# A change to a kernel

A Trainium2 kernel in raw Bass for eight cores. Each change is traced through the code before it is run; then its result is given, and at the end why.

## The inputs

The reference program's inputs, by name, type and shape, before any split over the cores:

~~~text
L0_attn_x: float32 [8, 2048, 1024]
L0_attn_Wq: float32 [1024, 1024]
L0_attn_Wk: float32 [1024, 1024]
L0_attn_Wv: float32 [1024, 1024]
L0_attn_Wo: float32 [1024, 1024]
L0_attn_gamma: float32 [1024]
L0_attn_beta: float32 [1024]
L0_attn_Wg1: float32 [1024, 64]
L0_attn_Wg2: float32 [64, 1024]
L0_ffn_W: float32 [1024, 1024]
L0_ffn_b: float32 [1024]
L0_ffn_lora_down: float32 [4, 100]
L0_ffn_lora_up: float32 [50, 4]
L0_ffn_down_aux: float32 [100, 1024]
L0_ffn_up_aux: float32 [1024, 50]
~~~

## The kernel

This version passes the check below. Parts that the changes do not touch are left out, as marked.

~~~python
import numpy as np
import ml_dtypes
import concourse.bass as bass
import concourse.mybir as mybir
from concourse.bass_utils import run_bass_kernel_spmd
F32 = mybir.dt.float32
BF16 = mybir.dt.bfloat16
I32 = mybir.dt.int32
AF = mybir.ActivationFunctionType
ALU = mybir.AluOpType
T = 2048
E = 1024
H = 16
DH = 64
CH = 128
NCH = T // CH
NPAIR = H // 2
NTILE = T // 128
TB = 256
NB = T // TB
EPS = 1e-5
NRING = 6
WQ, WK, WV, WF, WO = range(5)
BF = np.dtype(ml_dtypes.bfloat16)
def A(ten, row0, col0, dims, rowcount=None):
    stride = ten.shape[1]
    if rowcount is None:
        rowcount = ten.shape[0] - row0
    return bass.AP(ten, row0 * stride + col0, [[stride, rowcount]] + list(dims))
def _build_slopes(n):
    def po2(m):
        start = 2.0 ** (-(2.0 ** (-(np.log2(m) - 3))))
        return [start * start ** i for i in range(m)]
    if np.log2(n).is_integer():
        return po2(n)
    closest = 2 ** int(np.floor(np.log2(n)))
    return po2(closest) + _build_slopes(2 * closest)[0::2][: n - closest]
def _consts():
    s = np.array(_build_slopes(H), dtype=np.float32)
    s = (s * np.float32(1.0 + 1e-5)).astype(np.float64)
    j = np.arange(CH, dtype=np.float64)
    diff = j[None, None, :] - j[None, :, None]
    m = np.where(diff >= 0, np.exp(-s[:, None, None] * diff), 0.0)
    maskt = np.zeros((CH, H * CH))
    for w in range(2):
        for r in range(2):
            for i in range(4):
                c0 = w * 1024 + r * 512 + i * 128
                maskt[:, c0:c0 + 128] = m[2 * (4 * w + i) + r]
    lamq = np.exp(-s[:, None] * (j + 1.0)[None, :])
    lamqb = np.zeros((128, NPAIR * CH))
    for p in range(NPAIR):
        lamqb[0:64, p * CH:(p + 1) * CH] = lamq[2 * p][None, :]
        lamqb[64:128, p * CH:(p + 1) * CH] = lamq[2 * p + 1][None, :]
    lamk = np.exp(-s[:, None] * (CH - 1.0 - j)[None, :])
    lamc = np.exp(-s * CH)
    lamcols = np.zeros((128, H + NPAIR))
    lamcols[:, 0:H] = lamk.T
    for p in range(NPAIR):
        lamcols[0:64, H + p] = lamc[2 * p]
        lamcols[64:128, H + p] = lamc[2 * p + 1]
    return dict(
        maskt=maskt.astype(BF), lamqb=lamqb.astype(BF),
        lamcols=lamcols.astype(BF).astype(np.float32), identb=np.eye(128, dtype=BF))
def block_steps(b, fill):
    g, h, t = 2 * b, 2 * b + 1, 2 * b + 4
    n = len(fill)
    at = {i: [] for i in range(-1, n)}
    at[-1] += [("t1", b + 1), ("s", g, 0)]
    if b <= 2:
        at[0] += [("nt", g - 1), ("s", g, 1)] + [("qkv", g)] * (b == 1) + [("kt", g)]
        at[1] += [("y", g - 1)]
        at[3] += [("gd", b, 0)]
        at[4] += [("gd", b, 1)]
    else:
        at[-1] += [("gd", b, 0)]
        at[0] += [("s", g, 1), ("qkv", g), ("gd", b, 1), ("kt", g)]
    at[2] += [("qkv", g)] * (b == 2) + [("sv", g), ("kvm", g), ("ost", g), ("kvd", g + 1)]
    at[5] += [("no", g)]
    at[6 if n > 12 else 7] += [("nt", g)]
    at[7] += [("s", h, 0)]
    if n > 12:
        at[8] += [("y", g)]
    if n == 20:
        at[9] += [("s", h, 1), ("qkv", h)]
        at[10] += [("kt", h)]
        at[11] += [("sv", h), ("kvm", h), ("ost", h), ("kvd", h + 1)]
        at[14] += [("no", h)]
        at[16] += [("nt", h)]
        at[18] += [("y", h)]
    elif n == 16:
        at[8] += [("s", h, 1), ("qkv", h), ("kt", h)]
        at[9] += [("sv", h), ("kvm", h), ("ost", h), ("kvd", h + 1)]
        at[11] += [("no", h)]
        at[12] += [("nt", h)]
        at[14] += [("y", h)]
    else:
        at[8] += [("s", h, 1), ("kt", h), ("y", g)]
        at[9] += [("qkv", h), ("sv", h), ("kvm", h), ("ost", h), ("kvd", h + 1)]
        at[11] += [("no", h)]
    if b + 2 < NB:
        c0, c1, m0, m1 = (1, 3, 8, 10) if n == 12 else (8, 10, 12, 14) if n == 16 else (8, 12, 12, 17)
        at[c0] += [("xc", b + 2, 0)]
        at[c1] += [("xc", b + 2, 1)]
        at[m0] += [("xb", b + 2, 0)]
        at[m1] += [("xb", b + 2, 1)]
    if b + 3 < NB:
        at[n - 8 if n > 12 else 6] += [("xst", t + 2)]
        at[n - 7 if n > 12 else 7] += [("xst", t + 3)]
        at[n - 2] += [("sb", b + 3)]
    at[n - 1] += [("qh", g + 2), ("qh", h + 2)]
    s = list(at[-1])
    for i, u in enumerate(fill):
        s.append(u)
        s += at[i]
    return s
def four(kind, b):
    return [(kind, b, u) for u in range(4)]
def both(w):
    s = []
    for k in range(4):
        s += [("st", w, k, 1), ("st", w, k + 4, 0)]
    return s + [("st", w, k, 1) for k in range(4, 8)]
def make_steps():
    s = [("ld", WQ, 0), ("ld", WQ, 1), ("ld", WQ, 2), ("xst", 0), ("xst", 1), ("xn", 0), ("xt", 0),
         ("xn", 1), ("xt", 1), ("ld", WQ, 3), ("ld", WQ, 4), ("ld", WQ, 5), ("xst", 2), ("ld", WQ, 6),
         ("ld", WQ, 7), ("xst", 3), ("xn", 2), ("xn", 3)]
    s += [("ld", WK, k) for k in range(8)] + [("small",)] + [("ld", WF, k) for k in range(8)]
    s += [("st", WQ, 0, 0), ("st", WQ, 1, 0), ("xt", 2), ("st", WQ, 2, 0), ("xt", 3), ("st", WQ, 3, 0)]
    s += both(WQ) + [("lam",)]
    s += [("st", WK, k, 0) for k in range(4)] + both(WK) + [("half",)]
    s += [("ld", WV, 0), ("ld", WV, 1), ("ld", WV, 2), ("ld", WV, 3), ("ld", WV, 4), ("xst", 4), ("xst", 5), ("xn", 4), ("xn", 5)]
    s += [("ld", WV, k) for k in range(5, 8)]
    s += [("lp",), ("lu", 0), ("lu", 1), ("st", WF, 0, 0), ("t1", 0), ("st", WF, 1, 0), ("t1", 1),
          ("st", WF, 2, 0), ("st", WF, 3, 0)]
    s += both(WF)
    for k in range(8):
        s += [("st", WV, k, 0)]
        if k in (1, 2):
            s += [("xt", k + 3)]
        if k in (3, 4):
            s += [("gd", 0, k - 3)]
        if k >= 4:
            s += [("Q", 2, k - 4)]
    s += [("ld", WO, k) for k in range(6)] + [("qh", 0), ("kvd", 0), ("qh", 1), ("ld", WO, 6),
                                              ("ld", WO, 7)]
    s += [("s", 0, 0), ("V", 1, 0), ("s", 0, 1), ("kt", 0), ("V", 1, 1), ("qkv", 0),
          ("sv", 0), ("kvm", 0), ("ost", 0), ("kvd", 1), ("V", 1, 2), ("s", 1, 0), ("V", 1, 3),
          ("s", 1, 1), ("kt", 1), ("no", 0), ("K", 2, 0), ("nt", 0), ("xst", 6), ("K", 2, 1), ("qkv", 1), ("sv", 1),
          ("kvm", 1), ("ost", 1), ("kvd", 2), ("K", 2, 2), ("y", 0), ("xst", 7), ("K", 2, 3),
          ("no", 1), ("qh", 2), ("qh", 3), ("sb", 3)]
    s += block_steps(1, four("V", 2) + four("O", 0) + four("F", 2))
    for b in range(2, NB - 3):
        s += block_steps(b, four("Q", b + 1) + four("O", b - 1) + four("F", b + 1) + four("K", b + 1)
                         + four("V", b + 1))
    for b in range(NB - 3, NB - 1):
        s += block_steps(b, four("Q", b + 1) + four("O", b - 1) + four("K", b + 1) + four("V", b + 1))
    b = NB - 1
    g, h = 2 * b, 2 * b + 1
    s += [("s", g, 0), ("F", b - 1, 0), ("s", g, 1), ("qkv", g), ("kt", g), ("F", b - 1, 1),
          ("sv", g), ("ost", g), ("gd", b, 0), ("s", h, 0), ("F", b - 1, 2), ("F", b - 1, 3),
          ("s", h, 1), ("gd", b, 1), ("kvm", g), ("O", b - 1, 0), ("no", g), ("O", b - 1, 1),
          ("qkv", h), ("sv", h), ("ost", h), ("O", b - 1, 2), ("nt", g), ("O", b - 1, 3), ("F", b, 0),
          ("y", g), ("no", h), ("F", b, 1), ("F", b, 2), ("nt", h), ("F", b, 3), ("y", h),
          ("OL", 0, 0), ("OL", 0, 1), ("OL", 1, 0), ("OL", 1, 1)]
    return s
def build():
    nc = bass.Bass("TRN2", target_bir_lowering=False)
    dx = nc.dram_tensor("x", [T, E], F32, kind="ExternalInput").ap()
    dxt = nc.dram_tensor("xt", [NB * 128, 2048], F32, kind="ExternalInput").ap()
    dws = [nc.dram_tensor(n, [E, E], F32, kind="ExternalInput").ap()
           for n in ("wq", "wk", "wv", "wt", "wo")]
    dwg1 = nc.dram_tensor("wg1", [128, 512], F32, kind="ExternalInput").ap()
    dwg2 = nc.dram_tensor("wg2", [128, 512], F32, kind="ExternalInput").ap()
    dcol = nc.dram_tensor("cols", [128, 48], F32, kind="ExternalInput").ap()
    ddaux = nc.dram_tensor("daux", [100, E + 64], F32, kind="ExternalInput").ap()
    duaux = nc.dram_tensor("uauxt", [50, E + 128], F32, kind="ExternalInput").ap()
    dmaskt = nc.dram_tensor("maskt", [128, H * CH], BF16, kind="ExternalInput").ap()
    dlamqb = nc.dram_tensor("lamqb", [128, 1024], BF16, kind="ExternalInput").ap()
    didb = nc.dram_tensor("identb", [128, 128], BF16, kind="ExternalInput").ap()
    dstat = nc.dram_tensor("stat", [T, 2], F32, kind="Internal").ap()
    dy = nc.dram_tensor("y", [NB * 128, 2048], F32, kind="ExternalOutput").ap()
    cur = 16768
    off = {}
    def mk(name, shape, dt, at=None):
        nonlocal cur
        size = shape[1] * (2 if dt == BF16 else 4)
        if at is None:
            cur = (cur + 63) // 64 * 64
            at = cur
            cur += size
        off[name] = at
        return nc.alloc_sbuf_tensor_at(name, shape, dt, offset=at)
    WS = [mk(n, [128, 8192], BF16) for n in ("WQ", "WK", "WV", "WF", "WO")]
    WG1 = mk("WG1", [128, 1024], BF16)
    WG2 = mk("WG2", [128, 512], BF16)
    RING = [mk(f"RING{i}", [128, 1024], F32) for i in range(NRING)]
    XN = [mk(f"XN{i}", [128, 1024], BF16) for i in range(2)]
    XNT = [mk(f"XNT{i}", [128, 2048], BF16) for i in range(3)]
    QT = [mk(f"QT{i}", [128, 2048], BF16) for i in range(3)]
    KT = [mk(f"KT{i}", [128, 2048], BF16) for i in range(2)]
    VO = [mk(f"VO{i}", [128, 2048], BF16) for i in range(2)]
    G = [mk(f"G{i}", [128, 2048], BF16) for i in range(2)]
    TH = mk("TH", [128, 2048], F32)
    UN = mk("UN", [128, 1024], BF16)
    YT = mk("YT", [128, 2048], BF16)
    SAB = mk("SAB", [128, 2048], BF16)
    QH = [mk(f"QH{i}", [128, 1024], BF16) for i in range(2)]
    KTM = mk("KTM", [128, 1024], BF16)
    KVS = [mk(f"KVS{i}", [128, 512], BF16) for i in range(2)]
    KVD = mk("KVD", [128, 512], BF16)
    ON = mk("ON", [128, 1024], BF16)
    SG = [mk(f"SG{i}", [128, 512], F32) for i in range(2)]
    MASKT = mk("MASKT", [128, 2048], BF16)
    LAMQB = mk("LAMQB", [128, 1024], BF16)
    LAMKB = mk("LAMKB", [128, 1024], BF16)
    LAMCB = mk("LAMCB", [128, 512], BF16)
    IDB = mk("IDB", [128, 128], BF16)
    WARM = mk("WARM", [128, 1], BF16)
    TD = [mk(f"TD{i}", [128, 512], BF16) for i in range(2)]
    U4 = mk("U4", [128, 1024], BF16)
    COLS = mk("COLS", [128, 48], F32)
    HALF = mk("HALF", [128, 16], F32)
    BSX = [mk(f"BSX{i}", [128, 12], F32) for i in range(2)]
    BSO = [mk(f"BSO{i}", [128, 12], F32) for i in range(2)]
    MVX = [mk(f"MVX{i}", [128, 2], F32) for i in range(2)]
    MVO = [mk(f"MVO{i}", [128, 2], F32) for i in range(2)]
    RSO = [mk(f"RSO{i}", [128, 2], F32) for i in range(2)]
    VEX = [mk(f"VEX{i}", [128, 1], F32) for i in range(2)]
    VEO = [mk(f"VEO{i}", [128, 1], F32) for i in range(2)]
    EXPO = mk("EXPO", [128, 1], F32)
    assert cur <= 229344, f"sbuf over budget: {cur}"
    ST = [mk(f"ST{i}", [128, 512], F32, at=off[f"XN{i}"]) for i in range(2)]
    DAUXB = mk("DAUXB", [100, 1088], BF16, at=off["YT"])
    UAUXB = mk("UAUXB", [50, 1152], BF16, at=off["SAB"])
    PR = [nc.alloc_psum_tensor(f"pr{i}", [128, 512], F32) for i in range(4)]
    PS = nc.alloc_psum_tensor("ps", [128, 1024], F32)
    PO = nc.alloc_psum_tensor("po", [128, 1024], F32)
    ABANK = [PS[:, 0:512], PS[:, 512:1024], PO[:, 0:512], PO[:, 512:1024]]
    def sem(name):
        return nc.alloc_semaphore(name)
# ... lines 242 to 251 left out
    s_expo = sem("exponent_set")
    s_xmv = sem("x_mean_var")
    s_xve = sem("x_var_eps")
    s_ove = sem("o_var_eps")
    s_xrs = sem("x_rstd")
    s_xn = sem("xn_ready")
    s_xt = sem("xn_transposed")
    s_kt = sem("k_transposed")
    s_nt = sem("o_transposed")
    s_xte = sem("xnt_stored")
    s_st = [sem(f"stat{i}_stored") for i in range(2)]
    s_sb = sem("stats_spread")
    s_xc = sem("xt_centred")
    s_xb = sem("xnt_scaled")
    s_w = {(w, k): sem(f"w{w}_{k}_loaded") for w in range(5) for k in range(8)}
    s_kv0 = sem("kv_zeroed")
    s_u = sem("unit_summed")
    s_ua = sem("unit_stored_act")
    s_ud = sem("unit_stored_dve")
    s_qh = sem("qh_scaled")
    s_s = sem("scores_summed")
    s_mk = sem("scores_masked")
    s_ktm = sem("ktm_stored")
    s_o = sem("o_summed")
    s_kvm = sem("kv_summed")
    s_kvd = sem("kv_decayed")
    s_kv = sem("kv_ready")
    s_omv = sem("o_mean_var")
    s_ors = sem("o_rstd")
    s_onm = sem("o_neg_mean_rstd")
    s_no = sem("o_normed")
    s_un = sem("o_affine")
    s_y = sem("y_ready")
    s_res = sem("residual_added")
    s_fin = sem("last_residual_added")
    STEPS = make_steps()
    LOADS = [("x", t) for t in range(6)]
    for b in range(NB):
        if b + 3 < NB:
            LOADS += [("x", 2 * b + 6), ("x", 2 * b + 7), ("n", b + 3, 0), ("n", b + 3, 1)]
        LOADS += [("r", b, 0), ("r", b, 1)]
    RPOS = {e: n for n, e in enumerate(LOADS)}
    def loaded(e):
        return s_ring[RPOS[e] % NRING], 16 * (RPOS[e] // NRING + 1)
    def slot(e):
        return RING[RPOS[e] % NRING]
    TURNS = []
    for st in STEPS:
        if st[0] in ("Q", "K", "V", "F", "O", "OL", "lp", "lu", "t1", "xt", "kt", "nt", "kvm"):
            TURNS.append(st)
        elif st[0] == "gd":
            TURNS += [st + (0,), st + (1,)]
    TURN = {u: n for n, u in enumerate(TURNS)}
    OTHER = {"xt": s_xte, "kt": s_ktm, "nt": s_un, "kvm": s_kv}
    STREAM = {}
    for st in STEPS:
        if st[0] == "st" and st[2] == 7:
            STREAM[st] = [("st", "QKVF"[st[1]], st[3], u) for u in range(4)]
    SUM, EMPTIED = {}, {}
    na, nd, nu = 0, 0, 0
    for st in STEPS:
        for u in STREAM.get(st, [st + (0,), st + (1,)] if st[0] == "gd" else [st]):
            if u[0] in OTHER:
                EMPTIED[u] = (OTHER[u[0]], u[1] + 1 + (u == ("nt", NCH - 1)))
            elif u in TURN or st in STREAM:
                nu += 1
                SUM[u] = nu
                if u[0] in ("O", "OL"):
                    nd += 1
                    EMPTIED[u] = (s_ud, nd)
                else:
                    na += 1
                    EMPTIED[u] = (s_ua, na)
    BEFORE, held = {}, [None] * 4
    for st in STEPS:
        if st[0] == "st" and st[2] == 0 and st[3] == 1:
            for u in range(4):
                v = ("st", "QKVF"[st[1]], 1, u)
                BEFORE[v], held[u] = held[u], v
        for u in [st + (0,), st + (1,)] if st[0] == "gd" else [st]:
            if u in TURN:
                BEFORE[u], held[TURN[u] % 4] = held[TURN[u] % 4], u
    def bank(u):
        return PR[TURN[u] % 4]
    def bank16(u):
        return PR[TURN[u] % 4][:].bitcast(BF16)
    def summed(u):
        return s_u, SUM[u]
    def bank_free(u):
        return EMPTIED[BEFORE[u]]
    def normalised(b):
        return (s_xte, 2 * b + 2) if b < 3 else (s_xb, 2 * (b - 2))
    def last_sum(b):
        return s_u, max(SUM[u] for u in SUM if u[0] in "QKVF" and u[1] == b or u[:1] == ("st",) and u[2] == b)
    def stored(kind, b, u):
        return EMPTIED.get((kind, b, u)) or EMPTIED[("st", kind, b, u)]
    WLOADS = [(w, k) for w in (WQ, WK, WF, WV, WO) for k in range(8)]
    def stream_bank(w, b, u):
        return PR[u][:] if b else ABANK[u]
    def sp_program(sp):
        sp.dma_start(out=IDB[:], in_=didb).then_inc(s_id, 16)
        def store(b, h):
            sp.wait_ge(s_res, 4 * b + 2 * h + 2)
            n = RPOS[("r", b, h)]
            sp.dma_start(out=dy[b * 128:(b + 1) * 128, h * 1024:(h + 1) * 1024],
                         in_=RING[n % NRING][:]).then_inc(s_out[n % NRING], 16)
        nout = [0] * NRING
        for n, e in enumerate(LOADS):
            i = n % NRING
            if n >= NRING:
                old = LOADS[n - NRING]
                if old[0] == "x":
                    sp.wait_ge(s_xn if old[1] < 6 else s_xmv, old[1] + 1)
                elif old[0] == "n":
                    sp.wait_ge(s_xb, 2 * (old[1] - 3) + old[2] + 1)
                elif old[0] == "r":
                    store(old[1], old[2])
                    nout[i] += 1
                    sp.wait_ge(s_out[i], 16 * nout[i])
            if e[0] == "x":
                if e[1] in (4, 6):
                    sp.wait_ge(s_w[{4: (WF, 2), 6: (WV, 7)}[e[1]]], 16)
                src = dx[e[1] * 128:(e[1] + 1) * 128, :]
            else:
                if e == ("r", 0, 0):
                    sp.wait_ge(s_w[(WO, 3)], 16)
                src = dxt[e[1] * 128:(e[1] + 1) * 128, e[2] * 1024:(e[2] + 1) * 1024]
            sp.dma_start(out=RING[i][:], in_=src).then_inc(s_ring[i], 16)
            if e == ("x", 3):
                sp.dma_start(out=COLS[:], in_=dcol).then_inc(s_cols, 16)
            if e == ("x", 5):
                sp.wait_ge(s_w[(WV, 4)], 16)
                for dst, src in ((LAMQB, dlamqb), (MASKT, dmaskt)):
                    sp.dma_start(out=dst[:], in_=src).then_inc(s_m, 16)
        for e in LOADS[-NRING:]:
            if e[0] == "r" and e[1] < NB - 1:
                store(e[1], e[2])
                nout[RPOS[e] % NRING] += 1
        b = NB - 1
        for c in range(2):
            for u in range(2):
                n = RPOS[("r", b, u)]
                if c == 0:
                    sp.wait_ge(s_res, 4 * b + u + 1)
                else:
                    sp.wait_ge(s_fin, u + 1)
                sp.dma_start(
                    out=bass.AP(dy.tensor, b * 128 * 2048 + u * 1024 + c * 128,
                                [[2048, 128], [256, 4], [1, 128]]),
                    in_=A(RING[n % NRING], 0, c * 128, [[256, 4], [1, 128]])).then_inc(s_last, 16)
        for i in range(NRING):
            if nout[i]:
                sp.wait_ge(s_out[i], 16 * nout[i])
        sp.wait_ge(s_last, 64)
    def dve_program(dve):
        nst = 0
        def mean_var(lo, hi, bst, mv):
            nonlocal nst
            dve.bn_stats(out=bst[:, 0:6], in_=lo)
            dve.bn_stats(out=bst[:, 6:12], in_=hi).then_inc(s_bst, 1)
            nst += 1
            dve.wait_ge(s_bst, nst)
            return dve.bn_aggr(out=mv[:], in_=bst[:])
        for st in STEPS:
            kind = st[0]
            if kind == "xst":
                t = st[1]
                src = slot(("x", t))
                dve.wait_ge(*loaded(("x", t)))
                if t >= 2:
                    dve.wait_ge(s_xmv, t - 1)
                    if t < 8:
                        dve.wait_ge(s_xn, t - 1)
                    else:
                        dve.wait_ge(s_st[t % 2], 16 * ((t - 6) // 2))
                mean_var(src[:, 0:512], src[:, 512:1024], BSX[t % 2], MVX[t % 2]).then_inc(s_xmv, 1)
            elif kind == "xn":
                t = st[1]
                dve.wait_ge(s_xrs, t + 1)
                if t >= 2:
                    dve.wait_ge(s_xt, t - 1)
                dve.tensor_scalar(out=XN[t % 2][:], in0=slot(("x", t))[:],
                                  scalar1=MVX[t % 2][:, 0:1], scalar2=MVX[t % 2][:, 1:2],
                                  op0=ALU.subtract, op1=ALU.mult).then_inc(s_xn, 1)
            elif kind == "xb":
                b, h = st[1], st[2]
                dve.wait_ge(s_xc, 2 * (b - 3) + h + 1)
                dve.wait_ge(*last_sum(b - 3))
                dve.tensor_tensor(out=A(XNT[b % 3], 0, h * 1024, [[256, 4], [1, 256]]),
                                  in0=A(slot(("n", b, h)), 0, 0, [[256, 4], [1, 256]]),
                                  in1=A(ST[b % 2], 0, 1, [[0, 4], [2, 256]]),
                                  op=ALU.mult).then_inc(s_xb, 1)
            elif kind == "ost":
                g = st[1]
                dve.wait_ge(s_o, g + 1)
                if g >= 2:
                    dve.wait_ge(s_omv, g - 1)
                    dve.wait_ge(s_onm, g - 1)
                mean_var(PO[:, 0:512], PO[:, 512:1024], BSO[g % 2], MVO[g % 2]).then_inc(s_omv, 1)
            elif kind == "half":
                dve.wait_ge(s_cols, 16)
                dve.tensor_scalar(out=HALF[:], in0=COLS[:, 8:24], scalar1=0.5, scalar2=None,
                                  op0=ALU.mult).then_inc(s_half, 1)
            elif kind == "s":
                g, w = st[1], st[2]
                if g == 0 and w == 0:
                    dve.wait_ge(s_m, 2 * 16)
                dve.wait_ge(s_s, 2 * g + w + 1)
                if g >= 1:
                    dve.wait_ge(s_o, g)
                dve.tensor_tensor(out=SAB[:, w * 1024:(w + 1) * 1024], in0=PS[:],
                                  in1=MASKT[:, w * 1024:(w + 1) * 1024],
                                  op=ALU.mult).then_inc(s_mk, 1)
            elif kind == "kt":
                g = st[1]
                dve.wait_ge(s_kt, g + 1)
                if g == 0:
                    dve.wait_ge(s_lam, 1)
                if g >= 1:
                    dve.wait_ge(s_kvm, g)
                dve.tensor_tensor(out=KTM[:], in0=bank16(st), in1=LAMKB[:],
                                  op=ALU.mult).then_inc(s_ktm, 1)
            elif kind == "kvm":
                g = st[1]
                dve.wait_ge(s_kvm, g + 1)
# ... lines 477 to 479 left out
            elif kind == "y":
# ... lines 481 to 484 left out
                if b >= 1 and c == 0:
                    dve.wait_ge(*summed(("O", b - 1, 3)))
                for i in range(2 if g == NCH - 1 else 1):
                    n = 4 if g == NCH - 1 else 8
                    if i == 1:
                        dve.wait_ge(s_un, g + 2)
# ... lines 491 to 505 left out
            elif kind == "OL":
                c, u = st[1], st[2]
                n = 4 * (NB - 1) + 2 * c + u
                dve.wait_ge(*summed(st))
                dve.wait_ge(*stored("F", NB - 1, 2 * u + 1))
                dve.wait_ge(s_res, n - 1)
                dve.tensor_tensor(out=SG[n % 2][:], in0=bank(st)[:],
                                  in1=A(G[(NB - 1) % 2], 0, u * 1024 + c * 128, [[256, 4], [1, 128]]),
                                  op=ALU.mult).then_inc(s_ud, 1)
                if c == 1:
                    dve.wait_ge(*EMPTIED[st])
                    dve.wait_ge(*loaded(("r", NB - 1, u)))
                    acc = A(slot(("r", NB - 1, u)), 0, c * 128, [[256, 4], [1, 128]])
                    dve.tensor_tensor(out=acc, in0=acc,
                                      in1=A(SG[n % 2], 0, 0, [[128, 4], [1, 128]]),
                                      op=ALU.add).then_inc(s_fin, 1)
    def act_program(act):
        act.wait_ge(s_id, 16)
        act.activation(out=WARM[:], in_=IDB[:, 0:1], func=AF.Silu)
        def ffn_out(b, u, psum, st):
            if b >= 2:
                act.wait_ge(*EMPTIED[("O", b - 2, u)])
            if b == 0 and u == 0:
                act.wait_ge(s_cols, 16)
            for i in range(2):
                oc = 2 * u + i
                ins = act.activation(out=G[b % 2][:, oc * 256:(oc + 1) * 256],
                                     in_=psum[:, i * 256:(i + 1) * 256],
                                     func=AF.Silu, bias=COLS[:, oc:oc + 1])
            ins.then_inc(s_ua, 1)
        for st in STEPS:
            kind = st[0]
            if kind == "xt":
                t = st[1]
                act.wait_ge(s_xt, t + 1)
                act.activation(out=A(XNT[t // 2 % 3], 0, t % 2 * 128, [[256, 8], [1, 128]]),
                               in_=bank16(st), func=AF.Copy).then_inc(s_xte, 1)
            elif kind == "st" and st[2] == 7:
                w, b = st[1], st[3]
                for u in range(4):
                    v = ("st", "QKVF"[w], b, u)
                    act.wait_ge(*summed(v))
                    if w == WF:
                        ffn_out(b, u, stream_bank(w, b, u), v)
                    else:
                        act.activation(out=(QT, KT, VO)[w][b][:, u * 512:(u + 1) * 512],
                                       in_=stream_bank(w, b, u), func=AF.Silu).then_inc(s_ua, 1)
# ... lines 553 to 585 left out
            elif kind in ("Q", "K"):
                b, u = st[1], st[2]
                act.wait_ge(*summed(st))
                if kind == "Q" and u == 0 and b >= 3:
                    act.wait_ge(s_qh, 2 * b - 4)
                dst = QT[b % 3] if kind == "Q" else KT[b % 2]
                act.activation(out=dst[:, u * 512:(u + 1) * 512],
                               in_=bank(st)[:], func=AF.Silu).then_inc(s_ua, 1)
# ... lines 594 to 598 left out
            elif kind == "F":
                b, u = st[1], st[2]
                act.wait_ge(*summed(st))
                ffn_out(b, u, bank(st)[:], st)
            elif kind == "no":
                g = st[1]
                act.wait_ge(s_onm, g + 1)
                if g >= 1:
                    act.wait_ge(s_nt, g)
                act.activation(out=ON[:], in_=A(PO, 0, 0, [[64, 8], [512, 2], [1, 64]]),
                               func=AF.Identity, bias=RSO[g % 2][:, 1:2],
                               scale=RSO[g % 2][:, 0:1]).then_inc(s_no, 1)
            elif kind == "nt":
                g = st[1]
                act.wait_ge(s_nt, g + 1)
# ... lines 614 to 625 left out
    def pe_program(pe):
        def transposes(st, src):
            for f in range(8):
                mm = pe.matmul(bank16(st)[:, f * 128:(f + 1) * 128], src(f), IDB[:],
                               start=(f == 0), stop=(f == 7), is_transpose=True)
            return mm
        def low_rank(b, u, bank0, bank1, last=False):
            for j in range(2):
                for r, out in ((0, bank0), (1, bank1)):
                    oc = 2 * (u + r) + j
                    mm = pe.matmul(out[:, j * 256:(j + 1) * 256],
                                   U4[64 * r:64 * r + 64, oc * 128:(oc + 1) * 128],
                                   TD[b % 2][64 * r:64 * r + 64, 256 - 256 * r:512 - 256 * r],
                                   start=(j == 0 and not last), stop=(j == 1 and last),
                                   tile_position=(64 * r, 0))
                    if j == 1 and last:
                        mm.then_inc(s_u, 1)
        for st in STEPS:
            kind = st[0]
            if kind == "xt":
                t = st[1]
                if t <= 1:
# ... lines 648 to 651 left out
                if t >= 4:
                    pe.wait_ge(*bank_free(st))
                pe.wait_ge(s_xn, t + 1)
                transposes(st, lambda f: XN[t % 2][:, f * 128:(f + 1) * 128]).then_inc(s_xt, 1)
            elif kind == "kt":
                g = st[1]
                b, c = g // 2, g % 2
                pe.wait_ge(*bank_free(st))
                pe.wait_ge(*stored("K", b, 3))
                transposes(st, lambda f: KT[b % 2][:, f * 256 + c * 128:f * 256 + (c + 1) * 128]
                           ).then_inc(s_kt, 1)
            elif kind == "nt":
                g = st[1]
                pe.wait_ge(*bank_free(st))
                pe.wait_ge(s_no, g + 1)
                transposes(st, lambda f: ON[:, f * 128:(f + 1) * 128]).then_inc(s_nt, 1)
            elif kind == "st":
                w, k, b = st[1], st[2], st[3]
                pe.wait_ge(s_w[(w, k)], 16)
                if k == 0 and w == WQ:
                    if b == 0:
                        for i in range(18):
                            pe.matmul(PO[:, 512:640], IDB[:], IDB[:], start=True, stop=True)
                    pe.wait_ge(s_xte, 2 * b + 2)
                for u in range(4):
                    if k == 0 and b == 1:
# ... lines 678 to 680 left out
                    if w == WV:
                        c, n = u // 2, u % 2
                        mm = pe.matmul(stream_bank(w, b, u),
                                       XNT[b][:, k * 256 + c * 128:k * 256 + (c + 1) * 128],
                                       WS[w][:, k * 1024 + n * 512:k * 1024 + (n + 1) * 512],
                                       start=(k == 0), stop=(k == 7))
                    else:
                        for j in range(2):
                            oc = 2 * u + j
# ... lines 690 to 725 left out
            elif kind == "gd":
# ... lines 727 to 731 left out
                for i in range(2):
                    m0 = pe.matmul(bank(u0)[:, i * 256:(i + 1) * 256],
                                   WG2[0:64, (2 * d + i) * 128:(2 * d + i + 1) * 128], TD[b % 2][0:64, 0:256],
                                   start=(i == 0), stop=(i == 1), tile_position=(0, 0))
                    m1 = pe.matmul(bank(u1)[:, i * 256:(i + 1) * 256],
                                   WG2[64:128, (2 * d + i) * 128:(2 * d + i + 1) * 128],
                                   TD[b % 2][64:128, 256:512],
                                   start=(i == 0), stop=(i == 1), tile_position=(64, 0))
                m0.then_inc(s_u, 1)
                m1.then_inc(s_u, 1)
            elif kind in ("Q", "K", "F", "O"):
                b, u = st[1], st[2]
                w = {"Q": WQ, "K": WK, "F": WF, "O": WO}[kind]
                src = YT if kind == "O" else XNT[b % 3]
                pe.wait_ge(*bank_free(st))
                if kind == "F" and u % 2 == 0:
# ... lines 748 to 777 left out
            elif kind == "OL":
                c, u = st[1], st[2]
                pe.wait_ge(*bank_free(st))
                for k in range(8):
                    if k % 4 == 0:
                        pe.wait_ge(s_y, 2 * (NB - 1) + c + 1 + c * (k // 4))
                    for j in range(4):
                        oc = 4 * u + j
# ... lines 786 to 790 left out
            elif kind == "s":
# ... lines 792 to 795 left out
                if g == 0 and w == 0:
                    pe.wait_ge(*EMPTIED[("st", "V", 0, 1)])
                else:
                    pe.wait_ge(s_mk, 2 * g + w)
                for i in range(4):
# ... lines 801 to 806 left out
                mm.then_inc(s_s, 1)
            elif kind == "qkv":
                g = st[1]
                pe.wait_ge(s_qh, g + 1)
                if g == 0:
                    pe.wait_ge(s_kv0, 1)
                    pe.wait_ge(*EMPTIED[("st", "V", 0, 3)])
                else:
                    pe.wait_ge(s_kv, g)
                    pe.wait_ge(s_no, g)
                for p in range(8):
                    for r in range(2):
                        pe.matmul(PO[:, r * 512 + p * 64:r * 512 + (p + 1) * 64],
                                  QH[g % 2][r * 64:(r + 1) * 64, p * 128:(p + 1) * 128],
                                  KVS[g % 2][r * 64:(r + 1) * 64, p * 64:(p + 1) * 64],
                                  start=(p == 0), stop=False, tile_position=(64 * r, 0))
            elif kind == "sv":
                g = st[1]
                b, c = g // 2, g % 2
# ... lines 826 to 835 left out
                mm.then_inc(s_o, 1)
            elif kind == "kvm":
                g = st[1]
                b, c = g // 2, g % 2
# ... lines 840 to 848 left out
                mm.then_inc(s_kvm, 1)
    def pool_program(pool):
        pool.memset(KVS[0][:], 0.0).then_inc(s_kv0, 1)
        pool.memset(EXPO[:], -0.5).then_inc(s_expo, 1)
        pool.wait_ge(s_expo, 1)
        for st in STEPS:
            kind = st[0]
            if kind == "ld":
                w, k = st[1], st[2]
                n = WLOADS.index((w, k))
                if n == 0:
                    pool.wait_ge(s_id, 16)
                if n >= 6:
                    pool.wait_ge(s_w[WLOADS[n - 6]], 16)
                pool.dma_start(out=WS[w][:, k * 1024:(k + 1) * 1024],
                               in_=dws[w][k * 128:(k + 1) * 128, :]).then_inc(s_w[(w, k)], 16)
            elif kind == "small":
                pool.dma_start(out=DAUXB[:], in_=ddaux).then_inc(s_c, 16)
                pool.dma_start(out=UAUXB[:], in_=duaux).then_inc(s_c, 16)
                pool.dma_start(out=WG2[:], in_=dwg2).then_inc(s_c, 16)
                pool.dma_start(out=A(WG1, 0, 0, [[128, 8], [1, 64]]),
                               in_=bass.AP(dwg1.tensor, 0, [[512, 128], [64, 8], [1, 64]])
                               ).then_inc(s_c, 16)
            elif kind == "xst":
                t = st[1]
                pool.wait_ge(s_xmv, t + 1)
                if t >= 2:
                    pool.wait_ge(s_xrs, t - 1)
                pool.tensor_scalar(out=VEX[t % 2][:], in0=MVX[t % 2][:, 1:2], scalar1=EPS,
                                   scalar2=None, op0=ALU.add).then_inc(s_xve, 1)
                pool.wait_ge(s_xve, t + 1)
                pool.tensor_tensor(out=MVX[t % 2][:, 1:2], in0=VEX[t % 2][:], in1=EXPO[:],
                                   op=ALU.pow).then_inc(s_xrs, 1)
                if t >= 6:
                    pool.wait_ge(s_xrs, t + 1)
                    pool.dma_start(out=dstat[t * 128:(t + 1) * 128, :],
                                   in_=MVX[t % 2][:]).then_inc(s_st[t % 2], 16)
            elif kind == "sb":
                b = st[1]
                for i in range(2):
                    pool.wait_ge(s_st[i], 16 * (b - 2))
                if b <= 4:
                    pool.wait_ge(s_xt, 5 + b % 2)
                else:
                    pool.wait_ge(s_xb, 2 * (b - 4))
                pool.dma_start(out=ST[b % 2][:],
                               in_=bass.AP(dstat.tensor, b * 512, [[0, 128], [1, 512]])).then_inc(s_sb, 16)
            elif kind == "xc":
                b, h = st[1], st[2]
                pool.wait_ge(s_sb, 16 * (b - 2))
                pool.wait_ge(*loaded(("n", b, h)))
                acc = A(slot(("n", b, h)), 0, 0, [[256, 4], [1, 256]])
                pool.tensor_tensor(out=acc, in0=acc, in1=A(ST[b % 2], 0, 0, [[0, 4], [2, 256]]),
                                   op=ALU.subtract).then_inc(s_xc, 1)
            elif kind == "ost":
                g = st[1]
                pool.wait_ge(s_omv, g + 1)
                if g >= 2:
                    pool.wait_ge(s_no, g - 1)
                pool.tensor_scalar(out=VEO[g % 2][:], in0=MVO[g % 2][:, 1:2], scalar1=EPS,
                                   scalar2=None, op0=ALU.add).then_inc(s_ove, 1)
                pool.wait_ge(s_ove, g + 1)
                pool.tensor_tensor(out=RSO[g % 2][:, 0:1], in0=VEO[g % 2][:], in1=EXPO[:],
                                   op=ALU.pow).then_inc(s_ors, 1)
                pool.wait_ge(s_ors, g + 1)
                pool.tensor_scalar(out=RSO[g % 2][:, 1:2], in0=MVO[g % 2][:, 0:1],
                                   scalar1=RSO[g % 2][:, 0:1], scalar2=-1.0,
                                   op0=ALU.mult, op1=ALU.mult).then_inc(s_onm, 1)
            elif kind == "qh" and st[1] < NCH:
                g = st[1]
                b, c = g // 2, g % 2
                pool.wait_ge(*stored("Q", b, 3))
                if g == 0:
                    pool.wait_ge(s_m, 2 * 16)
                if g >= 2:
                    pool.wait_ge(s_o, g - 1)
                pool.tensor_tensor(out=A(QH[g % 2], 0, 0, [[128, 8], [1, 128]]),
                                   in0=A(QT[b % 3], 0, c * 128, [[256, 8], [1, 128]]),
                                   in1=A(LAMQB, 0, 0, [[128, 8], [1, 128]]),
                                   op=ALU.mult).then_inc(s_qh, 1)
            elif kind == "kvd" and st[1] < NCH - 1:
                g = st[1]
                if g == 0:
                    pool.wait_ge(s_kv0, 1)
                    pool.wait_ge(s_lam, 2)
                else:
                    pool.wait_ge(s_kv, g)
                pool.tensor_tensor(out=KVD[:], in0=KVS[g % 2][:], in1=LAMCB[:],
# ... lines 937 to 946 left out
            elif kind == "OL" and st[1] == 0:
                c, u = st[1], st[2]
                n = 4 * (NB - 1) + 2 * c + u
                e = ("r", NB - 1, u)
                pool.wait_ge(*EMPTIED[st])
                pool.wait_ge(*loaded(e))
# ... lines 953 to 955 left out
    with nc.Block() as block:
# ... lines 957 to 960 left out
        block.tensor(pe_program)
    return nc
_NC_CACHE = {}
def kernel(L0_attn_x, L0_attn_Wq, L0_attn_Wk, L0_attn_Wv, L0_attn_Wo,
# ... lines 965 to 972 left out
    def cont(a):
        return np.ascontiguousarray(a, dtype=f32)
    def beside(aux, factor, times):
        z = np.zeros((aux.shape[0], 60), dtype=f32)
        return cont(np.concatenate([aux] + [factor, z] * times, axis=1))
    wg1 = np.asarray(L0_attn_Wg1, dtype=f32).reshape(8, 128, DH)
    wg2 = np.asarray(L0_attn_Wg2, dtype=f32).reshape(DH, 4, 2, 128)
# ... lines 980 to 991 left out
    xs = np.ascontiguousarray(np.asarray(L0_attn_x, dtype=f32))
    xt = np.ascontiguousarray(
        xs.reshape(8, NB, TB, 8, 128).transpose(0, 1, 4, 3, 2).reshape(8, NB * 128, 2048))
    in_maps = [dict(shared, x=xs[b], xt=xt[b]) for b in range(8)]
    res = run_bass_kernel_spmd(nc, in_maps, core_ids=list(range(8)))
    out = np.stack([np.asarray(res.results[b]["y"], dtype=f32) for b in range(8)])
    out = out.reshape(8, NB, 128, 8, TB).transpose(0, 1, 4, 3, 2).reshape(8, T, E)
    return np.ascontiguousarray(out)
~~~

## The check

Each version is built for the chip and then run in the instruction-level simulator with its race detector on. The run must end, and the outputs must be finite and agree with the reference within bounds. A version can fail by a data race, a semaphore race, a deadlock, NaN or inf, wrong values, a read of memory that it has not written, or a refusal by the build. The simulator fills memory that was never written with NaN and refuses most reads of bytes that still belong to an earlier tile.

## Change 1, to the kernel above

~~~diff
--- before.py
+++ after.py
@@ -72,6 +72,9 @@
         at[1] += [("y", g - 1)]
         at[3] += [("gd", b, 0)]
         at[4] += [("gd", b, 1)]
+    if b == 1:
+        at[3] += [("xst", t), ("xst", t + 1)]
+        at[4] += [("xn", t), ("xn", t + 1)]
     else:
         at[-1] += [("gd", b, 0)]
         at[0] += [("s", g, 1), ("qkv", g), ("gd", b, 1), ("kt", g)]
@@ -98,8 +101,11 @@
         at[8] += [("s", h, 1), ("kt", h), ("y", g)]
         at[9] += [("qkv", h), ("sv", h), ("kvm", h), ("ost", h), ("kvd", h + 1)]
         at[11] += [("no", h)]
-    if b + 2 < NB:
-        c0, c1, m0, m1 = (1, 3, 8, 10) if n == 12 else (8, 10, 12, 14) if n == 16 else (8, 12, 12, 17)
+    if b == 1:
+        at[6] += [("xt", t)]
+        at[9] += [("xt", t + 1)]
+    if 4 <= b + 2 < NB:
+        c0, c1, m0, m1 = (8, 10, 12, 14) if n == 16 else (8, 12, 12, 17)
         at[c0] += [("xc", b + 2, 0)]
         at[c1] += [("xc", b + 2, 1)]
         at[m0] += [("xb", b + 2, 0)]
@@ -146,9 +152,9 @@
                                               ("ld", WO, 7)]
     s += [("s", 0, 0), ("V", 1, 0), ("s", 0, 1), ("kt", 0), ("V", 1, 1), ("qkv", 0),
           ("sv", 0), ("kvm", 0), ("ost", 0), ("kvd", 1), ("V", 1, 2), ("s", 1, 0), ("V", 1, 3),
-          ("s", 1, 1), ("kt", 1), ("no", 0), ("K", 2, 0), ("nt", 0), ("xst", 6), ("K", 2, 1), ("qkv", 1), ("sv", 1),
-          ("kvm", 1), ("ost", 1), ("kvd", 2), ("K", 2, 2), ("y", 0), ("xst", 7), ("K", 2, 3),
-          ("no", 1), ("qh", 2), ("qh", 3), ("sb", 3)]
+          ("s", 1, 1), ("kt", 1), ("no", 0), ("K", 2, 0), ("nt", 0), ("K", 2, 1), ("qkv", 1), ("sv", 1),
+          ("kvm", 1), ("ost", 1), ("kvd", 2), ("K", 2, 2), ("y", 0), ("K", 2, 3),
+          ("no", 1), ("qh", 2), ("qh", 3)]
     s += block_steps(1, four("V", 2) + four("O", 0) + four("F", 2))
     for b in range(2, NB - 3):
         s += block_steps(b, four("Q", b + 1) + four("O", b - 1) + four("F", b + 1) + four("K", b + 1)
@@ -285,11 +291,13 @@
     s_res = sem("residual_added")
     s_fin = sem("last_residual_added")
     STEPS = make_steps()
-    LOADS = [("x", t) for t in range(6)]
+    LOADS = [("x", t) for t in range(8)]
     for b in range(NB):
-        if b + 3 < NB:
-            LOADS += [("x", 2 * b + 6), ("x", 2 * b + 7), ("n", b + 3, 0), ("n", b + 3, 1)]
+        if 4 <= b + 3 < NB:
+            LOADS += [("n", b + 3, 0), ("n", b + 3, 1)]
         LOADS += [("r", b, 0), ("r", b, 1)]
+        if b + 4 < NB:
+            LOADS += [("x", 2 * b + 8), ("x", 2 * b + 9)]
     RPOS = {e: n for n, e in enumerate(LOADS)}
     def loaded(e):
         return s_ring[RPOS[e] % NRING], 16 * (RPOS[e] // NRING + 1)
@@ -340,7 +348,7 @@
     def bank_free(u):
         return EMPTIED[BEFORE[u]]
     def normalised(b):
-        return (s_xte, 2 * b + 2) if b < 3 else (s_xb, 2 * (b - 2))
+        return (s_xte, 2 * b + 2) if b < 4 else (s_xb, 2 * (b - 3))
     def last_sum(b):
         return s_u, max(SUM[u] for u in SUM if u[0] in "QKVF" and u[1] == b or u[:1] == ("st",) and u[2] == b)
     def stored(kind, b, u):
@@ -361,9 +369,9 @@
             if n >= NRING:
                 old = LOADS[n - NRING]
                 if old[0] == "x":
-                    sp.wait_ge(s_xn if old[1] < 6 else s_xmv, old[1] + 1)
+                    sp.wait_ge(s_xn if old[1] < 8 else s_xmv, old[1] + 1)
                 elif old[0] == "n":
-                    sp.wait_ge(s_xb, 2 * (old[1] - 3) + old[2] + 1)
+                    sp.wait_ge(s_xb, 2 * (old[1] - 4) + old[2] + 1)
                 elif old[0] == "r":
                     store(old[1], old[2])
                     nout[i] += 1
@@ -420,10 +428,10 @@
                 dve.wait_ge(*loaded(("x", t)))
                 if t >= 2:
                     dve.wait_ge(s_xmv, t - 1)
-                    if t < 8:
+                    if t < 10:
                         dve.wait_ge(s_xn, t - 1)
                     else:
-                        dve.wait_ge(s_st[t % 2], 16 * ((t - 6) // 2))
+                        dve.wait_ge(s_st[t % 2], 16 * ((t - 8) // 2))
                 mean_var(src[:, 0:512], src[:, 512:1024], BSX[t % 2], MVX[t % 2]).then_inc(s_xmv, 1)
             elif kind == "xn":
                 t = st[1]
@@ -435,7 +443,7 @@
                                   op0=ALU.subtract, op1=ALU.mult).then_inc(s_xn, 1)
             elif kind == "xb":
                 b, h = st[1], st[2]
-                dve.wait_ge(s_xc, 2 * (b - 3) + h + 1)
+                dve.wait_ge(s_xc, 2 * (b - 4) + h + 1)
                 dve.wait_ge(*last_sum(b - 3))
                 dve.tensor_tensor(out=A(XNT[b % 3], 0, h * 1024, [[256, 4], [1, 256]]),
                                   in0=A(slot(("n", b, h)), 0, 0, [[256, 4], [1, 256]]),
@@ -879,23 +887,23 @@
                 pool.wait_ge(s_xve, t + 1)
                 pool.tensor_tensor(out=MVX[t % 2][:, 1:2], in0=VEX[t % 2][:], in1=EXPO[:],
                                    op=ALU.pow).then_inc(s_xrs, 1)
-                if t >= 6:
+                if t >= 8:
                     pool.wait_ge(s_xrs, t + 1)
                     pool.dma_start(out=dstat[t * 128:(t + 1) * 128, :],
                                    in_=MVX[t % 2][:]).then_inc(s_st[t % 2], 16)
             elif kind == "sb":
                 b = st[1]
                 for i in range(2):
-                    pool.wait_ge(s_st[i], 16 * (b - 2))
-                if b <= 4:
-                    pool.wait_ge(s_xt, 5 + b % 2)
+                    pool.wait_ge(s_st[i], 16 * (b - 3))
+                if b <= 5:
+                    pool.wait_ge(s_xt, 7 + b % 2)
                 else:
-                    pool.wait_ge(s_xb, 2 * (b - 4))
+                    pool.wait_ge(s_xb, 2 * (b - 5))
                 pool.dma_start(out=ST[b % 2][:],
                                in_=bass.AP(dstat.tensor, b * 512, [[0, 128], [1, 512]])).then_inc(s_sb, 16)
             elif kind == "xc":
                 b, h = st[1], st[2]
-                pool.wait_ge(s_sb, 16 * (b - 2))
+                pool.wait_ge(s_sb, 16 * (b - 3))
                 pool.wait_ge(*loaded(("n", b, h)))
                 acc = A(slot(("n", b, h)), 0, 0, [[256, 4], [1, 256]])
                 pool.tensor_tensor(out=acc, in0=acc, in1=A(ST[b % 2], 0, 0, [[0, 4], [2, 256]]),
~~~

### Trace

1. Hunks, in the diff's order.
 - `block_steps`, first: adds `if b == 1:` with xst/xn for tiles 6 and 7, ahead of an existing `else:`.
 - `block_steps`, second: xt 6 and xt 7 in block 1; xc/xb only for target block 4 and up.
 - `make_steps`: drops xst 6, xst 7 and sb 3 from the prologue.
 - `LOADS`: eight x tiles first, no ("n",3,*), x tiles 8 and up moved after the r pair.
 - `normalised`: block 3 now uses `s_xte`; the `s_xb` count shifts by one block.
 - SP: `old[1] < 8`; the `s_xb` count uses `old[1] - 4`.
 - DVE xst and xb: thresholds 10 and 8; the `s_xc` count uses `b - 4`.
 - Pool xst, sb, xc: dstat from t = 8; `s_st` and `s_sb` use `b - 3`; `s_xt` 7 + b % 2; `s_xb` uses `b - 5`.

2. Ring order. LOADS is x0..x7 (0..7), r00, r01 (8, 9), x8, x9 (10, 11), n40, n41 (12, 13), r10, r11 (14, 15), x10, x11. With six slots, x6 takes slot 0 after `s_xn` >= 1 and x7 takes slot 1 after `s_xn` >= 2. r00 reuses x2's slot after `s_xn` >= 3, x8 reuses x4's after 5, and n40 reuses x6's after 7. x6 and x7 now have an xn, so `old[1] < 8` agrees with `s_xn`. x10 reuses x8's slot 4 after `s_xmv` >= 9. The ring closes.

3. Block 1, b = 1, t = 6, n = 12. Steps: xst 6, xst 7 after fill 3; xn 6, xn 7 after fill 4; xt 6 after fill 6; xt 7 after fill 9. DVE xn 6 waits `s_xrs` >= 7, which Pool raises after `s_xmv` >= 7, and `s_xt` >= 5, which frees XN0. The following xst 8 waits `s_xn` >= 7, so xn 6 has finished reading MVX[0] before it is rewritten. ACT stores xt 6 into XNT[6 // 2 % 3] = XNT[0] after `s_xt` >= 7. The readers of XNT[0] visible for block 0 are earlier PE matmuls, and the Trainium skill (TensorE) states that matmuls start and complete in program order. These additions hold in the printed lines.

4. Statistics. sb 4 is issued at the end of block 1: `s_st[0]` and `s_st[1]` >= 16*(4-3) = 16, which are the stores of t = 8 and t = 9. It waits `s_xt` >= 7 + 0 = 7, so XN0 (aliased by ST[0]) has been read by xt 6. For sb 5 the value is 8, covering xt 7 and XN1. sb 6 waits `s_xb` >= 2, both halves of block 4, the previous user of ST[0]. xc 4 waits `s_sb` >= 16. `normalised(4)` gives `s_xb` >= 2 and `normalised(3)` gives `s_xte` >= 8. The counts agree.

5. Which `if` owns the `else:` now? Before, it paired with `if b <= 2:`. The added `if b == 1:` stands between, at the same indentation, so `else:` pairs with `b == 1`. For b = 1 the result is as intended. For b >= 3 the first test fails and the else runs, as before. For b = 2 the `b <= 2` body runs and the else runs as well.

6. b = 2 is built by `range(2, NB - 3)` = 2, 3, 4, with g = 4 and n = 20. The lists:
 - at[-1]: t1 3, s 4 0, gd 2 0
 - at[0]: nt 3, s 4 1, kt 4, s 4 1, qkv 4, gd 2 1, kt 4
 - at[1]: y 3
 - at[2]: qkv 4, sv 4, kvm 4, ost 4, kvd 5
 - at[3]: gd 2 0; at[4]: gd 2 1.

 Steps gd 2 0, gd 2 1, s 4 1, kt 4 and qkv 4 occur twice.

7. Does the bookkeeping tolerate that? `TURN = {u: n ...}` keeps the last index. Counted from t1 3 as 0, TURNS is: t1 0; gd(2,0) 1, 2; Q(3,0) 3; nt 3 at 4; kt 4 at 5; gd(2,1) 6, 7; kt 4 at 8; Q(3,1) 9; Q(3,2) 10; kvm 4 at 11; Q(3,3) 12; gd(2,0) 13, 14; O(1,0) 15; gd(2,1) 16, 17. Banks relative to t1's, by last index: kt 4 has 8 % 4 = 0, gd(2,1,0) has 16 % 4 = 0, gd(2,1,1) and gd(2,0,0) have 1.

8. The `BEFORE` loop on relative bank 0: t1 3, then nt 3 (before it: t1 3), first kt 4 (before it: nt 3), first gd(2,1,0) (before it: kt 4), second kt 4. The last one overwrites the entry, so `BEFORE[("kt", 4)]` is gd(2,1,0). Both emissions of kt 4 use this final entry, because the programs are generated after the tables.

9. `EMPTIED` is overwritten too. Let m be `na` after Q(3,0). The first gd(2,1) makes m+1 and m+2; Q(3,1), Q(3,2), Q(3,3) make m+3 to m+5; the second gd(2,0) makes m+6 and m+7; the second gd(2,1,0) makes m+8. O(1,0) counts in `nd`. So `EMPTIED` of gd(2,1,0) ends as (`s_ua`, m+8).

10. PE at the first kt 4 executes `pe.wait_ge(*bank_free(st))`, that is `s_ua` >= m+8. Can ACT get there? The printed ACT branch for Q runs `act.wait_ge(*summed(st))`, and Q(3,1) is summed by PE only after this kt 4 in PE's stream. `SUM` gives Q(3,1) a value above every unit before it, so PE's earlier increments cannot meet it. ACT goes through its steps in order, so m+3 and everything later stay unreached. PE waits on ACT and ACT on PE.

11. Could a fault come even earlier? The first gd(2,0,0) has `BEFORE` = Q(3,1), also from the second pass over bank 1. The gd waits at 727 to 731 are left out, and so are ACT's gd lines, so that point is not relied on. If PE stops there, it is the same kind of hang.

12. Would the doubled s 4 1 race first? The second one's wait on `s_mk` is only >= 9, already needed by the first, and it would overwrite PS while DVE may still read it for the first mask product. In PE order, though, kt 4 stands between the two, and PE never passes it. That race is therefore not reached.

13. Weighing. The ring, statistics and moved-tile edits are consistent. The captured `else:` doubles five steps in block 2, and the rebuilt tables make the first kt 4 wait for a store that depends on PE matmuls behind it. That holds on every schedule and precedes the PS overwrite. Nothing printed refuses the doubled steps at build time, as all keys exist. The forecast is a deadlock.

Verdict before the run: it deadlocks (chance of passing: 2 in 100).

### Result

The version deadlocked.

~~~text
DeadlockException: Deadlock detected!
simulate(): machine quiescent with 5 timeline(s) still parked — deadlock:
  Core 0: PE waits for ACT, ACT waits for DVE, DVE waits for PE.
  Core 0: PE is stuck at I-3612 (EventSemaphore, just before kernel.py:741): unit_stored_act (Sem177) is 63 and must be >= 69. ACT I-1602 (Activation, kernel.py:591) would add 1, but comes 2 instructions after I-1600, where ACT is stuck; 111 more instructions would add to it.
  Core 0: ACT is stuck at I-1600 (EventSemaphore, just before kernel.py:591): y_ready (Sem192) is 3 and must be >= 4. DVE I-941 (TensorScalarPtr, kernel.py:499) would add 1, but comes 14 instructions after I-927, where DVE is stuck; 13 more instructions would add to it.
  Core 0: DVE is stuck at I-927 (EventSemaphore, just before kernel.py:470): scores_summed (Sem180) is 9 and must be >= 10. PE I-3657 (Matmult, kernel.py:811) would add 1, but comes 45 instructions after I-3612, where PE is stuck; 23 more instructions would add to it.
  Core 0: SP is stuck at I-158 (EventSemaphore, just before kernel.py:387): xnt_scaled (Sem134) is 0 and must be >= 1. DVE I-993 (TensorTensor, kernel.py:448) would add 1, but comes 66 instructions after I-927, where DVE is stuck; 7 more instructions would add to it.
  Core 0: PL is stuck at I-447 (EventSemaphore, just before kernel.py:916): o_mean_var (Sem187) is 4 and must be >= 5. DVE I-951 (BNStatsAggregate, kernel.py:422) would add 1, but comes 24 instructions after I-927, where DVE is stuck; 11 more instructions would add to it.
~~~

## Trying a fix

Steps 5 to 9 and 11 found it. PE stops at the first `gd` 2 0, before step 10's `kt` 4: `unit_stored_act` is 63, and the 69 required is step 9's m+3 with m = 66, the store of Q(3,1). The `else:` must belong to `if b <= 2:` again.

~~~diff
--- before.py
+++ after.py
@@ -73,7 +73,7 @@
         at[3] += [("gd", b, 0)]
         at[4] += [("gd", b, 1)]
-    if b == 1:
-        at[3] += [("xst", t), ("xst", t + 1)]
-        at[4] += [("xn", t), ("xn", t + 1)]
+        if b == 1:
+            at[3] += [("xst", t), ("xst", t + 1)]
+            at[4] += [("xn", t), ("xn", t + 1)]
     else:
         at[-1] += [("gd", b, 0)]
~~~

Nested in `if b <= 2:`, the new test leaves block 1 unchanged and emits each step of block 2 once, so `TURN`, `EMPTIED` and `BEFORE` match the streams again. The risk is whatever the hang hid from block 2 on: ring order, shifted counts, and `xt` 6 and 7 among the bank turns. `xt` 7 falls between F(2,1) and F(2,2), outside both pairs, and ring and counts close when recounted. A pass is likely. Chance of passing: 91 in 100.

The patched version passed the check.

The run confirms that the patched version gets through block 2 and agrees with the reference; it was not run on a chip. The patch cures the fault: each step of block 2 is emitted once, and block 1 keeps the list that the change gave it. It adds no wait, gives up no part of the change, and no other printed place has the slip. The ring, count and statistics hunks passed together; none was tested alone.

## Why change 1 failed

The rule is Python's: an `else:` belongs to the nearest open `if` at its own indentation. Before the change that was `if b <= 2:`, so the two bodies excluded each other and every block listed a step once. The tables keyed by step rely on that. With single steps, `BEFORE` names only units that stand earlier in PE's own stream. The Trainium skill (PSUM) has the ACT and DVE queues strict FIFO and matmuls in program order, so a chip would hang too (not run).

The trace in hindsight. Steps 5 and 6 decided it, with the overwriting found in steps 7 to 9. Step 10, "PE at the first kt 4 executes", is false: PE stops earlier, at the first gd 2 0. The first kt 4 would have wanted 74. Step 13, "make the first kt 4 wait", repeats this as the stopping place. Step 11 left the earlier stop open because the gd waits are left out, and its `BEFORE` = Q(3,1) gives exactly the number in the message. Step 10's "PE waits on ACT and ACT on PE" is also not the reported cycle, which runs through DVE. With `unit_stored_act` at 63, ACT stands before the store of the first gd 2 0, at a wait in left-out lines for `y_ready` >= 4, which y 3 would raise. DVE reaches y 3 only after s 4 1, whose scores PE has not summed. The captured `else:` also put gd 2 0 ahead of nt 3 and y 3. If y 3 waits for the store of nt 3, as the left-out lines probably have it, ACT would hang there even with correct tables. The patch removes this too. The PS overwrite of step 12 was not reached, and the patched version emits s 4 1 once, so it lacks that fault.

To carry over. When an `if` is inserted before an existing `else:`, check which test now owns it and list the steps for every block. Where tables are keyed by step, a step emitted twice can make its first occurrence wait on the second one's predecessor.
